# A change to a kernel

A Trainium2 kernel in raw Bass. Each change is traced through the code before it is run; then its result is given, and at the end why.

## The inputs

The reference program's inputs, by name, type and shape:

~~~text
L0_attn_x: float32 [4, 512, 128]
L0_attn_wq: float32 [1024, 128]
L0_attn_bq: float32 [1024]
L0_attn_wk: float32 [1024, 128]
L0_attn_bk: float32 [1024]
L0_attn_wv: float32 [1024, 128]
L0_attn_bv: float32 [1024]
L0_attn_wo: float32 [128, 1024]
L0_attn_bo: float32 [128]
L0_ffn_keys: float32 [16, 128]
L0_ffn_w1: float32 [16, 512, 128]
L0_ffn_b1: float32 [16, 512]
L0_ffn_w2: float32 [16, 128, 512]
L0_ffn_b2: float32 [16, 128]
L0_ffn_rw: float32 [16, 128]
L0_ffn_rb: float32 [16]
L0_c: float32 [4, 128]
L0_wmod: float32 [128, 768]
~~~

## The kernel

This version passes the check below. Parts that the changes do not touch are left out, as marked.

~~~python
import concourse.bass as bass
from concourse import mybir
from contextlib import ExitStack
B, S, E = 4, 512, 128
H, DH = 16, 64
HP = H * DH // 128
TOK = B * S
QT = S // 128
NX, F, TOPK = 16, 512, 4
FT = F // 128
UNITS = HP * B
# ... lines 12 to 25 stand in the diff
def slot_a(u, i):
    b, hp = divmod(u, HP)
# ... lines 28 to 34 stand in the diff
        return ("wo", b - 1, 1) if b else ("bvwo",)
    if hp == 5:
        return ("wo", b, 0)
    if b + 1 < B:
        return {0: ("ln1", b + 1), 2: ("v", b + 1, 0), 3: ("v", b + 1, 1), 4: ("v", b + 1, 2),
                6: ("v", b + 1, 3), 7: ("v", b + 1, 4)}[hp]
    return None
def slot_b(u, i):
    b, hp = divmod(u, HP)
    if i == 2 and b + 1 < B and hp in (3, 4, 6):
        return ("v", b + 1, {3: 5, 4: 6, 6: 7}[hp])
    if i == 0 and b and hp in (4, 5, 6):
        return ({4: "ln2", 5: "logit", 6: "count"}[hp], b - 1)
    if i == 0 and b == 0 and hp == 4:
        return ("logc",)
# ... lines 50 to 56 stand in the diff
    order = [("q", 0), ("k", 0), ("q", 1), ("k", 1)]
# ... lines 58 to 73 stand in the diff
    ds = bass.ds
    JOBS, JOB_AT, JOB_DONE = middle_counts()
    with ExitStack() as ctx:
        def sb(name, shape, dt=f32):
            return ctx.enter_context(nc.sbuf_tensor(name, shape, dt))
        def sem(name):
            return ctx.enter_context(nc.semaphore(name))
        b2_flat = nc.dram_tensor("b2_flat", (2, NX, E), f16).ap()
        xg = [nc.dram_tensor(f"xg{g}", (TILES * 128, ROW // 2), u32).ap() for g in range(GROUPS)]
        yk = [nc.dram_tensor(f"yk{g}", (ROWS + TILES * 128, E), f32).ap() for g in range(GROUPS)]
        x_tok = sb("x_tok", [128, B * QT, E])
        hb_words = sb("hb_words", [128, B, QT * ROW // 2], u32)
# ... lines 86 to 93 stand in the diff
        fw_flat = fw[:, :, :, :].rearrange("p x q f -> p (x q f)")
        at = [NX * 4 * F]
        def early(cols, dt=f32):
            words = cols if dt == f16 else 2 * cols
            at[0] -= words
# ... lines 99 to 105 stand in the diff
        zero = early(2 * E, f16)
        b2_raw = early(E)[0:NX, :]
        b2_hl = early(2 * E, f16)[0:NX, :].rearrange("x (n e) -> x n e", n=2)
        EARLY_EXPERT = at[0] // (4 * F)
        gate_a = sb("gate_a", [128, B, E])
        gate_b = sb("gate_b", [128, B, E])
# ... lines 112 to 118 stand in the diff
        bo_b = sb("bo_b", [128, E])
# ... lines 120 to 131 left out
        spread = tmp[:, 0, 0:QT * TOPK * NX].rearrange("p (t k x) -> p t k x", t=QT, k=TOPK)
# ... lines 133 to 148 stand in the diff
        rw_sb = sb("rw_sb", [128, NX])
# ... lines 150 to 157 left out
        logit = sb("logit", [128, QT, NX])
# ... lines 159 to 166 left out
        count = sb("count", [128, NX])
# ... lines 168 to 180 left out
        def late(cols, dt=f32):
            words = cols if dt == f32 else cols // 2
            part = vo[0][:, :, :, :].rearrange("p g i d -> p (g i d)")[:, end[0]:end[0] + words]
            end[0] += words
            return part if dt == f32 else part.bitcast(dt)
        xt = [late(2 * E, f16).rearrange("p (h t) -> p h t", h=2) for _ in range(XT)]
        meta = [late(2 * NX) for _ in range(XT)]
        b2_now = [late(E, f16)[0:2, :] for _ in range(4)]
# ... lines 189 to 220 stand in the diff
        keys_done, shifted, top_exp, w4_ready, taken_ready, slots_ready, owner_ready = (sem(n) for n in (
            "keys_done", "shifted", "top_exp", "w4_ready", "taken_ready", "slots_ready", "owner_ready"))
        b2_hi_done, b2_split, b2_out, b2_here = sem("b2_hi_done"), sem("b2_split"), sem("b2_out"), sem("b2_here")
        scattered = [sem(f"scattered{g}") for g in range(GROUPS)]
        ld_xt = [sem(f"ld_xt{n}") for n in range(XT)]
        up_mm, gelu_done, down_mm, y_ev = (sem(n) for n in (
# ... lines 227 to 238 left out
        def early_parts_used(engine):
            engine.wait_ge(cleared, 32 * GROUPS)
            engine.wait_ge(split_lo, 3)
# ... lines 242 to 248 stand in the diff
            def load_x(b):
                sp.dma_start(x_tok[:, b * QT:(b + 1) * QT, :],
                             x[b * S:(b + 1) * S, :].rearrange("(t p) e -> p t e", p=128)).then_inc(ld_x[b], 16)
            sp.dma_start(c_col[:, :], c_t).then_inc(ld_c, 16)
            load_x(0)
            sp.dma_start(ident[:, :], identity).then_inc(ld_wm, 16)
            sp.dma_start(wm, wmod.rearrange("p (m e) -> p m e", m=6)).then_inc(ld_wm, 16)
            sp.dma_start(w_raw[:, 0:2048], w_qkv[:, 0:2048]).then_inc(ld_wqk, 16)
# ... lines 257 to 266 stand in the diff
            sp.dma_start(rw_sb[:, :], rw_t).then_inc(ld_k, 16)
            sp.dma_start(rb_sb[:, :], rb_row).then_inc(ld_k, 16)
            sp.dma_start(tri_sb[:, :], tri).then_inc(ld_k, 16)
            sp.dma_start(num[:, :], numbers).then_inc(ld_k, 16)
# ... lines 271 to 280 left out
            for e in range(1, NX):
# ... lines 282 to 287 left out
                if e == EARLY_EXPERT:
# ... lines 289 to 295 stand in the diff
                if j == 0:
                    sp.wait_ge(scattered[g], 16 * 2 * QT * TOPK)
                if J >= XT:
                    sp.wait_ge(up_mm, J - XT + 1)
                part = xg[g][j * 128:(j + 1) * 128, :]
                sp.dma_start_transpose(out=xt[J % XT], in_=part[:, 0:E].bitcast(f16)).then_inc(ld_xt[J % XT], 16)
# ... lines 302 to 331 left out
        def _(pe):
# ... lines 333 to 387 left out
            def job_on_pe(job):
                kind = job[0]
                if kind in ("q", "k"):
# ... lines 391 to 401 stand in the diff
                        last = nc.tensor.transpose(bank[0][:, t * 128:(t + 1) * 128], tok_f32[:, t, :], ident[:, :])
                elif kind == "v":
                    if job[2] == 0:
                        pe.wait_ge(ln_lo, job[1] + 1)
                    last = v_product(job[1], job[2], bank[0][:, :])
                elif kind == "bvwo":
# ... lines 408 to 414 stand in the diff
                    mm(bank[0][:, 0:NX], ones[:, :], k_neg[:, :], start=True, stop=False)
# ... lines 416 to 432 stand in the diff
                        last = nc.tensor.transpose(bank[0][:, t * 128:(t + 1) * 128], tok_f32[:, t, :], ident[:, :])
                elif kind == "logit":
                    pe.wait_ge(mid_free, JOB_DONE[("ln2", job[1])])
                    for t in range(QT):
                        toks = slice(t * 128, (t + 1) * 128)
                        mm(bank[0][:, t * NX:(t + 1) * NX], h_f32[:, toks], k_w[:, :], start=True, stop=False)
                        last = mm(bank[0][:, t * NX:(t + 1) * NX], mid[:, toks], minus[:, :], start=False, stop=True)
                elif kind == "count":
# ... lines 441 to 447 left out
                    if second:
# ... lines 449 to 451 left out
                        for n in range(2 * QT):
                            last = mm(bank[0][:, QT * NX:(QT + 1) * NX], ones_h[:, :], taken[:, n // QT, n % QT, :],
                                      start=False, stop=n == 2 * QT - 1, skip_group_check=True)
                last.then_inc(mid_ready, 1)
# ... lines 456 to 475 stand in the diff
                    pe.wait_ge(exp_done, g * 2 + a + 1)
                    if g:
                        pe.wait_ge((pt_a, pt_b)[a], g)
                    for j in range(i + 1):
# ... lines 480 to 499 stand in the diff
                if u < UNITS:
                    scores(u, i)
# ... lines 502 to 519 stand in the diff
                    pe.wait_ge(gelu_done, (J - 2) * FT)
                for f in range(FT):
                    cols = slice(f * 128, (f + 1) * 128)
                    last = three(bank[4 + J % 3][:, cols], w1_now[J % 2][:, 0, cols], w1_now[J % 2][:, 1, cols],
                                 xt[J % XT][:, 0, :], xt[J % XT][:, 1, :])
                last.then_inc(up_mm, 1)
# ... lines 526 to 545 left out
        def _(act):
# ... lines 547 to 552 left out
            def ln_round(b):
                if b:
                    act.wait_ge(mid_free, JOB_DONE[("ln1", b)])
                else:
                    act.wait_ge(ln_f32, 1)
                A(h_hi(b), h_f32, ACT.Copy).then_inc(ln_hi, 1)
            def unscale(u, m):
                n = 2 * u + m
# ... lines 561 to 575 stand in the diff
            ln_round(0)
# ... lines 577 to 584 left out
            def first_values(k):
                act.wait_ge(v0_mm, k + 1)
                dst, src = v_out(0, k, bank[(7, 5, 1, 2, 3, 4, 6, 7)[k]][:, :])
                A(dst, src, ACT.Copy, scale=1.0 / WS).then_inc(v0_a, 1)
            act.wait_ge(consts, 1)
            act.wait_ge(wide_mm, 4)
# ... lines 591 to 623 stand in the diff
                    A(dst, src, ACT.Copy, scale=1.0 / WS).then_inc(mid_free, 1)
                elif kind == "ln2":
                    act.wait_ge(mid_ready, JOB_AT[job])
                    act.wait_ge(ln_lo, min(B, job[1] + 3))
                    A(h_f32, bank[0][:, :], ACT.Copy).then_inc(mid_free, 1)
                    A(mid[:, :], bank[0][:, :], ACT.Square).then_inc(mid_free, 1)
# ... lines 630 to 635 left out
            def expert_high(e):
# ... lines 637 to 639 left out
                A(fw[:, e, 0, :], stage[:, :], ACT.Copy, scale=WS).then_inc(fw_hi, 1)
# ... lines 641 to 647 stand in the diff
                    exps(u, i)
                if 0 <= g - LAG < STEPS:
# ... lines 650 to 668 stand in the diff
                if b and hp == 3 and i == 2:
# ... lines 670 to 672 left out
                if slot_b(u, i):
# ... lines 674 to 680 stand in the diff
                for f in range(FT):
                    cols = slice(f * 128, (f + 1) * 128)
                    A(g_f32[J % GR][:, cols], bank[4 + J % 3][:, cols], ACT.Gelu, bias=b1_now[J % 3][:, f:f + 1],
                      scale=1.0 / WS).then_inc(gelu_done, 1)
# ... lines 685 to 693 left out
        def _(dve):
            own = [0]
            def step(ins):
                own[0] += 1
                ins.then_inc(dve_own, 1)
                dve.wait_ge(dve_own, own[0])
# ... lines 700 to 743 left out
            v.tensor_tensor(h_lo(0), h_f32, h_hi(0), ALU.subtract).then_inc(ln_lo, 1)
            qkv_low(1)
            neighbours = [p ^ 1 for p in range(32)]
            def rotate(u, m):
                n = 2 * u + m
# ... lines 749 to 758 stand in the diff
            def first_values(k):
# ... lines 760 to 771 stand in the diff
            first_values(7)
# ... lines 773 to 802 stand in the diff
                    step(v.tensor_scalar(sign, gate, 0.0, 2.0, ALU.is_ge, ALU.mult))
                elif part == 1:
                    step(v.scalar_tensor_tensor(gate, gate, -1.0, gate, ALU.mult, ALU.max))
                elif part == 2:
                    step(v.tensor_scalar_max(gate, gate, 0.25))
                else:
# ... lines 809 to 818 stand in the diff
                                    ALU.mult, ALU.add).then_inc(mid_free, 1)
                elif kind == "v" and job[2] % 2 == 1:
                    dve.wait_ge(mid_ready, JOB_AT[job])
                    dst, src = v_out(job[1], job[2], bank[0][:, :])
                    v.tensor_scalar(dst, src, 1.0 / WS, None, ALU.mult).then_inc(mid_free, 1)
# ... lines 824 to 829 left out
                elif kind == "wo":
                    b, part = job[1:]
                    dve.wait_ge(mid_ready, JOB_AT[job])
                    src = bank[0][:, :].rearrange("p (i e) -> p i e", i=QT)
                    dst = mid[:, :].rearrange("p (i e) -> p i e", i=QT)
# ... lines 835 to 845 stand in the diff
                                logit_c[:, :].unsqueeze(1).broadcast_to([128, QT, NX]), ALU.add).then_inc(mid_free, 1)
            def choose(b):
                dve.wait_ge(mid_free, JOB_DONE[("logit", b)])
                for t in range(QT):
                    v.max(top[:, t, :], logit[:, t, :]).then_inc(dve_own, 1)
# ... lines 851 to 908 left out
            def prepare(hp, i):
# ... lines 910 to 921 left out
                    keep_size(1, i)
# ... lines 923 to 931 stand in the diff
                    statistics(b)
# ... lines 933 to 945 left out
                    place_rows(b // 2, i // 2)
# ... lines 947 to 957 stand in the diff
                    invert(u - 1)
                if 0 <= g - LAG < STEPS:
                    evacuate(g - LAG)
# ... lines 961 to 979 left out
                if b == 0:
# ... lines 981 to 993 stand in the diff
                t = g * 2 * QT + n
                dve.wait_ge(gates_kept, 2)
                dve.wait_ge(picked[n], 16 * (g + 1))
                total = mid[:, n % 4 * E:(n % 4 + 1) * E]
# ... lines 998 to 1001 left out
            def place_expert(J):
                g, j = divmod(J, TILES)
                if J == 0:
                    dve.wait_ge(fw_lo, NX)
# ... lines 1006 to 1012 stand in the diff
                v.tensor_copy(w1_now[J % 2], fw[:, ds(e, 1), 0:2, :].squeeze(1))
# ... lines 1014 to 1056 left out
        def _(pool):
            g = nc.gpsimd
            own = [0]
            def step(ins):
                own[0] += 1
                ins.then_inc(pool_own, 1)
                pool.wait_ge(pool_own, own[0])
            def rsqrt(ln, b):
                pool.wait_ge(consts, 2)
                pool.wait_ge(ln_var, LN_AT[(ln, b)])
# ... lines 1067 to 1082 stand in the diff
            every = [128, QT, E]
            def add_attention(b):
                pool.wait_ge(gates_kept, 1)
                pool.wait_ge(mid_free, JOB_DONE[("wo", b, 1)])
                part = mid[:, :].rearrange("p (t e) -> p t e", t=QT)
# ... lines 1088 to 1100 left out
            def send(group, n, k):
                t = group * 2 * QT + n
                if n == 0 and k == 0:
                    pool.wait_ge(cleared, 32 * GROUPS)
                if k == 0:
                    pool.wait_ge(slots_ready, 2 * group + n // QT + 1)
                    pool.wait_ge(row_lo, 2 * group + n // QT + 1)
                    pool.wait_ge(w4_ready, 2 * group + n // QT + 1)
                b, tile = divmod(t, QT)
                g.indirect_dma_start(out=xg[group], out_offset=bass.IndirectOffsetOnAxis(ap=slot[:, b, tile, k:k + 1], axis=0),
                                     in_=hb_words[:, b, tile * (ROW // 2):(tile + 1) * (ROW // 2)], in_offset=None).then_inc(scattered[group], 16)
# ... lines 1112 to 1118 left out
            pool.wait_ge(ld_b, 48)
# ... lines 1120 to 1126 stand in the diff
                    if b + 1 < B and (hp, m) == (0, 0):
# ... lines 1128 to 1134 left out
                    if u + 2 < UNITS:
                        rotated(u + 2, m)
                    if b and (hp, m) == (2, 1):
# ... lines 1138 to 1148 stand in the diff
            rows_low(B - 1)
# ... lines 1150 to 1157 left out
def kernel(**inputs):
# ... lines 1159 to 1165 left out
    laid = {
        "x": arr("L0_attn_x").reshape(TOK, E),
        "c_t": arr("L0_c").T,
        "wmod": arr("L0_wmod"),
        "w_qkv": np.concatenate([w.T for w in (wq, wk, wv)], axis=1),
        "b_qk": np.stack([v.reshape(HP, 128).T for v in (bq, bk)], axis=1),
# ... lines 1172 to 1190 left out
    freqs = np.arange(S, dtype=np.float32)[:, None] * (np.float32(1.0) / theta.astype(np.float32))[None, :]
    angle = np.concatenate([freqs, freqs], axis=1).astype(np.float64).T
    sign = np.where(np.arange(DH) % 2 == 0, -1.0, 1.0)[:, None]
# ... lines 1194 to 1200 stand in the diff
    for name, a in laid.items():
        a = np.ascontiguousarray(a)
# ... lines 1203 to 1208 left out
~~~

## The check

Each version is built for the chip and then run in the instruction-level simulator with its race detector on. The run must end, and the outputs must be finite and agree with the reference within bounds. A version can fail by a data race, a semaphore race, a deadlock, NaN or inf, wrong values, a read of memory that it has not written, or a refusal by the build. The simulator fills memory that was never written with NaN and refuses most reads of bytes that still belong to an earlier tile.

## Change 1, to the kernel above

~~~diff
--- before.py
+++ after.py
@@ -12,14 +12,15 @@
 STEPS = UNITS * QT
 WS = 16.0
 SCORE_SCALE = DH ** -0.5
+INV = 256.0
 EPS = 1e-5
 NEG = -1.0e30
-FAR = 3.0e38
 LAG = 3
 ROUND = float(2 ** 23)
 GROUPS = B // 2
 ROWS = 2 * S * TOPK
 TILES = ROWS // 128 + NX - 1
+PT_BLOCKS = 3 * (QT - 1) + QT
 XT, YR, GR = 8, 32, 4
 ROW = 2 * E + 4 * NX
 FLAG = 2
@@ -28,7 +29,7 @@
     if i == 0:
         return ("q", u + 2) if u + 2 < UNITS else None
     if i == 1:
-        return ("t", u - 2) if u >= 2 else None
+        return ("n", u - 2) if u >= 2 else None
     if i == 2:
         return ("k", u + 2) if u + 2 < UNITS else None
     if hp == 1:
@@ -50,7 +51,9 @@
     return None
 LN_ORDER = [(1, 0), (1, 1), (1, 2), (2, 0), (1, 3), (2, 1), (2, 2), (2, 3)]
 LN_AT = {key: n + 1 for n, key in enumerate(LN_ORDER)}
-TAIL = {0: ("t", UNITS - 1), 2: ("wo", B - 1, 1), 9: ("ln2", B - 1), 11: ("logit", B - 1), 13: ("count", B - 1)}
+TAIL = {0: ("n", UNITS - 1), 2: ("wo", B - 1, 1), 9: ("ln2", B - 1), 11: ("logit", B - 1), 13: ("count", B - 1)}
+SIN_ON_DVE = (0, 1) + tuple(range(UNITS - HP + 2, UNITS))
+SENDS = [0, 2, 3, 5, 6, 8, 9, 11, 12, 14, 15, 17, 18, 21, 25, 28, 32]
 GIVEN_FIRST = 8
 ADD_UP = 77
 def middle_counts():
@@ -58,16 +61,16 @@
     for u in range(UNITS):
         for i in range(QT):
             order += [job for job in (slot_a(u, i), slot_b(u, i)) if job]
-    order.append(("t", UNITS - 2))
+    order.append(("n", UNITS - 2))
     order += [TAIL[n] for n in sorted(TAIL)]
     at, done, total = {}, {}, 0
     for n, job in enumerate(order):
-        total += 2 if job[0] in ("t", "ln2") else 1
+        total += 2 if job[0] == "ln2" else 1
         at[job], done[job] = n + 1, total
     return order, at, done
 def adaln_block(nc, x, c_t, wmod, w_qkv, b_qk, bv_t, wo_t, bo_rows, keys_t, rw_t, rb_row, w12, b1_t, b2,
-                cos_sin, causal, identity, tri, numbers, spare, out):
-    f32, f16, u32 = mybir.dt.float32, mybir.dt.float16, mybir.dt.uint32
+                cos_sin, future, identity, tri, numbers, spare, out):
+    f32, f16, bf16, u32 = mybir.dt.float32, mybir.dt.float16, mybir.dt.bfloat16, mybir.dt.uint32
     ALU = mybir.AluOpType
     ACT = mybir.ActivationFunctionType
     AX = mybir.AxisListType
@@ -86,8 +89,7 @@
         hb = hb_words[:, :, :].bitcast(f16)
         w_hi = sb("w_hi", [128, 3, 1024], f16)
         w_lo = sb("w_lo", [128, 3, 1024], f16)
-        wo_hi = sb("wo_hi", [128, HP * E], f16)
-        wo_lo = sb("wo_lo", [128, HP * E], f16)
+        wo_sb = sb("wo_sb", [128, HP * E])
         vo = [sb(f"vo{n}", [128, HP, QT, 128]) for n in range(2)]
         fw = sb("fw", [128, NX, 4, F], f16)
         fw2 = fw[:, :, 2:4, :].rearrange("p x q f -> p x (q f)").bitcast(f32)
@@ -99,7 +101,7 @@
             part = fw_flat[:, at[0]:at[0] + words]
             return part if dt == f16 else part.bitcast(dt)
         w_raw = early(3 * 1024)
-        wo_raw = early(HP * E)
+        future_raw = early(128)
         bv_wide = early(HP * 128).rearrange("p (g e) -> p g e", g=HP)
         wm = early(6 * 128).rearrange("p (m e) -> p m e", m=6)
         silu_b = early(B * 128).rearrange("p (b e) -> p b e", b=B)
@@ -112,7 +114,9 @@
         scale_b = sb("scale_b", [128, B, E])
         shift_b = sb("shift_b", [128, B, E])
         ident = sb("ident", [128, 128])
-        mask = sb("mask", [128, S])
+        ident_b = sb("ident_b", [128, 128], bf16)
+        future_b = sb("future_b", [128, 128], bf16)
+        ident_h = sb("ident_h", [128, 128], f16)
         rope = sb("rope", [128, 2, S])
         bqk = sb("bqk", [128, 2, HP])
         bv_col = sb("bv_col", [128, HP])
@@ -133,16 +137,16 @@
         back_row = tmp[:, 0, QT * TOPK * NX:QT * (TOPK + 1) * NX].rearrange("p (t x) -> p t x", t=QT)
         mid = sb("mid", [128, S])
         raw = [sb(f"raw{m}", [128, S]) for m in range(2)]
-        rot_c = [sb(f"rot_c{m}", [128, S]) for m in range(2)]
         rot_s = [sb(f"rot_s{m}", [128, S]) for m in range(2)]
-        qk = sb("qk", [128, 2, 2, 2, S], f16)
+        qk = sb("qk", [128, 2, 2, S])
         p_sb = [[sb(f"p_sb{i}{a}", [128, (i + 1) * 128]) for a in range(2)] for i in range(QT)]
-        pt_sb = [[sb(f"pt_sb{s}{a}", [128, S]) for a in range(2)] for s in range(2)]
+        pt_sb = [sb(f"pt_sb{a}", [128, PT_BLOCKS, 128]) for a in range(2)]
         row_max = [sb(f"row_max{v}", [128, 2 * QT]) for v in range(2)]
         row_sum = [sb(f"row_sum{v}", [128, 2 * QT]) for v in range(2)]
-        row_inv = sb("row_inv", [128, QT, 2])
-        waited = sb("waited", [128, QT + 2])
-        ot = sb("ot", [128, 4, 2, S], f16)
+        row_inv = sb("row_inv", [128, 2 * QT])
+        inv_parts = sb("inv_parts", [128, 2, 2 * QT], f16)
+        waited = sb("waited", [128, 2])
+        ot = sb("ot", [128, 4, S])
         stage = sb("stage", [128, F])
         k_t = sb("k_t", [128, NX])
         k_w = sb("k_w", [128, NX])
@@ -189,32 +193,33 @@
         b2_rows = late(NX * E, f16).rearrange("p (x e) -> p x e", x=NX)
         assert end[0] <= HP * QT * 128
         w1_now = [p_sb[QT - 1][n][:, :].bitcast(f16).rearrange("p (q f) -> p q f", q=2) for n in range(2)]
-        w2_now = [pt_sb[n // 2][n % 2] for n in range(4)]
-        g_f32 = [rot_c[0], rot_c[1], rot_s[1], rot_s[0]]
+        w2_now = [pt_sb[n // 2][:, n % 2 * 4:n % 2 * 4 + 4, :].rearrange("p n d -> p (n d)") for n in range(4)]
+        g_f32 = [raw[0], raw[1], rot_s[1], rot_s[0]]
         y_all = vo[1][:, :, :, :].rearrange("p g i d -> p (g i d)")
         y_sb = [y_all[:, n * E:(n + 1) * E] for n in range(YR)]
-        ot_all = ot[:, :, :, :].rearrange("p n h s -> p (n h s)").bitcast(f32)
-        qk_all = qk[:, :, :, :, :].rearrange("p u m h s -> p (u m h s)").bitcast(f32)
+        ot_all = ot[:, :, :].rearrange("p n s -> p (n s)")
+        qk_all = qk[:, :, :, :].rearrange("p u m s -> p (u m s)")
         y_sel = [(ot_all, qk_all)[n // QT][:, n % QT * TOPK * E:(n % QT + 1) * TOPK * E].rearrange("p (k e) -> p k e", k=TOPK)
                  for n in range(2 * QT)]
-        bank = [ctx.enter_context(nc.psum_tensor(f"bank{n}", [128, 512], f32)) for n in range(8)]
+        bank = [ctx.enter_context(nc.psum_tensor(f"bank{n}", [128, 512], f32)) for n in range(4)]
+        pair = [ctx.enter_context(nc.psum_tensor(f"pair{n}", [128, 2, 512], f32)) for n in range(2)]
+        bank += [pair[n // 2][:, n % 2, :] for n in range(4)]
         ld_c, ld_wm, ld_k, ld_b, ld_bv = sem("ld_c"), sem("ld_wm"), sem("ld_k"), sem("ld_b"), sem("ld_bv")
         ld_wv, ld_wqk, ld_wo = sem("ld_wv"), sem("ld_wqk"), sem("ld_wo")
         ld_x = [sem(f"ld_x{b}") for b in range(B)]
-        consts, zeroed, cleared = sem("consts"), sem("zeroed"), sem("cleared")
+        consts, zeroed, cleared, bias_scaled, masks_here = (sem(n) for n in (
+            "consts", "zeroed", "cleared", "bias_scaled", "masks_here"))
         silu_e, silu_v, mod_mm, mod_ev, wide_mm, wide_ev = (sem(n) for n in (
             "silu_e", "silu_v", "mod_mm", "mod_ev", "wide_mm", "wide_ev"))
         split_hi, split_lo, dve_own, pool_own = sem("split_hi"), sem("split_lo"), sem("dve_own"), sem("pool_own")
         ln_var, ln_rstd, ln_xn, ln_tr, ln_f32, ln_hi, ln_lo = (sem(n) for n in (
             "ln_var", "ln_rstd", "ln_xn", "ln_tr", "ln_f32", "ln_hi", "ln_lo"))
         v0_mm, v0_a, v0_v = sem("v0_mm"), sem("v0_a"), sem("v0_v")
-        bv_here, wo_hi_done, wo_lo_done, gates_kept = (sem(n) for n in (
-            "bv_here", "wo_hi_done", "wo_lo_done", "gates_kept"))
+        bv_here, gates_kept = sem("bv_here"), sem("gates_kept")
         mid_ready, mid_free = sem("mid_ready"), sem("mid_free")
-        swapped, sin_done, cos_done, rot_sum, qk_hi_done, qk_lo_done = (sem(n) for n in (
-            "swapped", "sin_done", "cos_done", "rot_sum", "qk_hi_done", "qk_lo_done"))
-        score_mm, masked, exp_done, pt_mm, pt_a, pt_b, pv_mm, o_inv, o_ev = (sem(n) for n in (
-            "score_mm", "masked", "exp_done", "pt_mm", "pt_a", "pt_b", "pv_mm", "o_inv", "o_ev"))
+        swapped, sin_done, cos_done, rot_sum = sem("swapped"), sem("sin_done"), sem("cos_done"), sem("rot_sum")
+        score_mm, maxed, exp_done, pt_mm, pt_a, pt_b, pv_mm, o_inv = (sem(n) for n in (
+            "score_mm", "maxed", "exp_done", "pt_mm", "pt_a", "pt_b", "pv_mm", "o_inv"))
         fw_ld, fw_hi, fw_lo, fw2_ld = sem("fw_ld"), sem("fw_hi"), sem("fw_lo"), sem("fw2_ld")
         half_sum, gated, added = sem("half_sum"), sem("gated"), sem("added")
         tok_norm, tok_scaled, tok_ready, row_hi, row_lo = sem("tok_norm"), sem("tok_scaled"), sem("tok_ready"), sem("row_hi"), sem("row_lo")
@@ -242,7 +247,7 @@
             engine.wait_ge(b2_out, 16)
             engine.wait_ge(wide_mm, 4)
             engine.wait_ge(mid_free, JOB_DONE[("bvwo",)])
-            engine.wait_ge(wo_lo_done, 1)
+            engine.wait_ge(masks_here, 3)
         block = ctx.enter_context(nc.Block())
         @block.sync
         def _(sp):
@@ -257,10 +262,10 @@
             sp.dma_start(rope[:, :, :], cos_sin).then_inc(ld_b, 16)
             sp.dma_start(bqk[:, :, :], b_qk).then_inc(ld_b, 16)
             sp.dma_start(w_raw[:, 2048:3072], w_qkv[:, 2048:3072]).then_inc(ld_wv, 16)
-            sp.dma_start(mask[:, :], causal).then_inc(ld_b, 16)
+            sp.dma_start(future_raw, future).then_inc(ld_b, 16)
             sp.dma_start(bv_col[:, :], bv_t).then_inc(ld_bv, 16)
             sp.dma_start(bo_b[:, :], bo_rows).then_inc(ld_bv, 16)
-            sp.dma_start(wo_raw, wo_t).then_inc(ld_wo, 16)
+            sp.dma_start(wo_sb[:, :], wo_t).then_inc(ld_wo, 16)
             for b in range(1, B):
                 load_x(b)
             sp.dma_start(k_t[:, :], keys_t).then_inc(ld_k, 16)
@@ -289,7 +294,7 @@
                     early_parts_used(sp)
                 if e >= EARLY_EXPERT:
                     sp.dma_start(fw2[:, e, :], w12[e, :, F:2 * F]).then_inc(fw2_ld, 16)
-            sp.wait_ge(mid_free, JOB_DONE[("t", 3 * HP - 1)])
+            sp.wait_ge(mid_free, JOB_DONE[("n", 3 * HP - 1)])
             sp.dma_start(b2_rows[0:2, :, :], b2_flat).then_inc(b2_here, 16)
             def load_tile(J):
                 g, j = divmod(J, TILES)
@@ -391,11 +396,14 @@
                     project(job[1], "qk".index(kind))
                     return
                 take_bank(job)
-                if kind == "t":
-                    u = job[1]
-                    pe.wait_ge(o_ev, u + 1)
+                if kind == "n":
+                    pe.wait_ge(o_inv, job[1] + 1)
                     for i in range(QT):
-                        last = nc.tensor.transpose(bank[0][:, i * 128:(i + 1) * 128], vo[u // HP % 2][:, u % HP, i, :], ident[:, :])
+                        for part in range(2):
+                            for a in range(2):
+                                last = mm(bank[0][a * 64:a * 64 + 64, i * 128:(i + 1) * 128],
+                                          inv_parts[:, part, 2 * i + a:2 * i + a + 1].broadcast_to([128, DH]),
+                                          ident_h[:, :], start=part == 0, stop=part == 1, skip_group_check=True)
                 elif kind == "ln1":
                     pe.wait_ge(ln_xn, job[1] + 1)
                     for t in range(QT):
@@ -408,7 +416,7 @@
                     pe.wait_ge(bv_here, 1)
                     pe.wait_ge(ld_wo, 16)
                     for hp in range(HP):
-                        last = mm(bank[0][:, 0:E], bv_wide[:, hp, :], wo_raw[:, hp * E:(hp + 1) * E],
+                        last = mm(bank[0][:, 0:E], bv_wide[:, hp, :], wo_sb[:, hp * E:(hp + 1) * E],
                                   start=hp == 0, stop=hp == HP - 1)
                 elif kind == "logc":
                     pe.wait_ge(keys_done, 2)
@@ -416,17 +424,13 @@
                     last = mm(bank[0][:, 0:NX], ones[0:1, :], rb_sb[0:1, :], start=False, stop=True)
                 elif kind == "wo":
                     b, part = job[1:]
-                    pe.wait_ge(wo_lo_done, 1)
                     heads = range(part * 4, part * 4 + 4)
-                    pe.wait_ge(mid_free, JOB_DONE[("t", b * HP + part * 4 + 3)])
+                    pe.wait_ge(mid_free, JOB_DONE[("n", b * HP + part * 4 + 3)])
                     for i in range(QT):
                         toks = slice(i * 128, (i + 1) * 128)
                         for hp in heads:
-                            cols = slice(hp * E, (hp + 1) * E)
-                            for k, (o_part, w_part) in enumerate(((0, wo_hi), (0, wo_lo), (1, wo_hi))):
-                                last = mm(bank[0][:, toks], ot[:, hp % 4, o_part, toks], w_part[:, cols],
-                                          start=i == 0 and hp % 4 == 0 and k == 0, stop=hp % 4 == 3 and k == 2,
-                                          skip_group_check=True)
+                            last = mm(bank[0][:, toks], ot[:, hp % 4, toks], wo_sb[:, hp * E:(hp + 1) * E],
+                                      start=i == 0 and hp % 4 == 0, stop=hp % 4 == 3, skip_group_check=True)
                 elif kind == "ln2":
                     pe.wait_ge(tok_ready, job[1] + 1)
                     for t in range(QT):
@@ -456,20 +460,21 @@
             def scores(u, i):
                 g = u * QT + i
                 if i == 0:
-                    pe.wait_ge(qk_lo_done, u * 2 + 2)
+                    pe.wait_ge(rot_sum, u * 2 + 2)
                 if g >= 2:
-                    pe.wait_ge(masked, 2 * g - 2)
+                    pe.wait_ge(exp_done, 2 * g - 2)
                 elif g == 0:
                     pe.wait_ge(v0_a, 4)
                     pe.wait_ge(v0_v, 4)
+                    pe.wait_ge(masks_here, 3)
                 n = (i + 1) * 128
-                for k, (q_part, k_part) in enumerate(((0, 0), (0, 1), (1, 0))):
-                    for a in range(2):
-                        rows = slice(a * 64, a * 64 + 64)
-                        last = mm(bank[4 + (i % 2) * 2 + a][:, 0:n], qk[rows, u % 2, 0, q_part, i * 128:(i + 1) * 128],
-                                  qk[rows, u % 2, 1, k_part, 0:n], start=k == 0, stop=k == 2)
-                        if k == 2:
-                            last.then_inc(score_mm, 1)
+                for a in range(2):
+                    rows = slice(a * 64, a * 64 + 64)
+                    mm(pair[i % 2][:, a, 0:n], qk[rows, u % 2, 0, i * 128:(i + 1) * 128], qk[rows, u % 2, 1, 0:n],
+                       start=True, stop=False, skip_group_check=True)
+                for a in range(2):
+                    last = mm(pair[i % 2][:, a, n - 128:n], ident_b[:, :], future_b[:, :], start=False, stop=True, skip_group_check=True)
+                last.then_inc(score_mm, 1)
             def transposes(g):
                 i = g % QT
                 for a in range(2):
@@ -480,20 +485,20 @@
                         last = nc.tensor.transpose(bank[2 + a][:, j * 128:(j + 1) * 128],
                                                    p_sb[i][a][:, j * 128:(j + 1) * 128], ident[:, :])
                     last.then_inc(pt_mm, 1)
-            def values(g):
-                u, i = divmod(g, QT)
+            def values(u):
                 b, hp = divmod(u, HP)
-                pe.wait_ge(pt_a, g + 1)
-                pe.wait_ge(pt_b, g + 1)
-                if i == 0 and u:
-                    pe.wait_ge(o_ev, u)
-                if i == 0 and hp == 0 and b:
+                pe.wait_ge(pt_a, (u + 1) * QT)
+                pe.wait_ge(pt_b, (u + 1) * QT)
+                if u:
+                    pe.wait_ge(mid_free, JOB_DONE[("n", u - 1)])
+                if hp == 0 and b:
                     pe.wait_ge(mid_free, JOB_DONE[("v", b, 4)])
-                for a in range(2):
-                    for j in range(i + 1):
-                        last = mm(bank[1][:, i * 128 + a * 64:i * 128 + a * 64 + 64],
-                                  pt_sb[i % 2][a][:, j * 128:(j + 1) * 128],
-                                  vo[b % 2][:, hp, j, a * 64:a * 64 + 64], start=j == 0, stop=j == i)
+                if hp == 4 and b:
+                    pe.wait_ge(mid_free, JOB_DONE[("v", b, 7)])
+                for j in range(QT):
+                    for a in range(2):
+                        last = mm(bank[1][a * 64:a * 64 + 64, j * 128:S], vo[b % 2][:, hp, j, a * 64:a * 64 + 64],
+                                  pt_sb[a][:, 4 * j:3 * j + QT, :], start=j == 0, stop=j == QT - 1, skip_group_check=True)
                 last.then_inc(pv_mm, 1)
             for g in range(STEPS + QT):
                 u, i = divmod(g, QT)
@@ -502,18 +507,16 @@
                     if slot_a(u, i):
                         job_on_pe(slot_a(u, i))
                 elif i == 1:
-                    job_on_pe(("t", UNITS - 2))
-                if i == 1 and g - LAG - 2 >= 0:
-                    values(g - LAG - 2)
+                    job_on_pe(("n", UNITS - 2))
+                if i == 3 and u:
+                    values(u - 1)
                 if 0 <= g - LAG < STEPS:
                     transposes(g - LAG)
-                if i > 0 and g - LAG - 1 >= 0:
-                    values(g - LAG - 1)
                 if u < UNITS and slot_b(u, i):
                     job_on_pe(slot_b(u, i))
             def up(J):
                 if J == 0:
-                    pe.wait_ge(masked, 2 * STEPS)
+                    pe.wait_ge(exp_done, 2 * STEPS)
                 pe.wait_ge(expert_here, J + 1)
                 pe.wait_ge(ld_xt[J % XT], 16 * (J // XT + 1))
                 if J >= 3:
@@ -561,15 +564,10 @@
                 if n >= 2:
                     act.wait_ge(rot_sum, n - 1)
                 elif n == 0:
-                    act.wait_ge(ld_b, 48)
+                    act.wait_ge(bias_scaled, 1)
                 act.wait_ge(mid_ready, JOB_AT[("qk"[m], u)])
                 A(raw[m][:, :], bank[0][:, :], ACT.Identity, bias=bqk[:, m, u % HP:u % HP + 1],
-                  scale=1.0 / WS).then_inc(mid_free, 1)
-            def qk_round(u, m):
-                act.wait_ge(rot_sum, u * 2 + m + 1)
-                if u >= 2:
-                    act.wait_ge(score_mm, (u - 1) * 2 * QT)
-                A(qk[:, u % 2, m, 0, :], rot_c[m][:, :], ACT.Copy).then_inc(qk_hi_done, 1)
+                  scale=(-SCORE_SCALE / WS, 1.0 / WS)[m]).then_inc(mid_free, 1)
             def v_out(b, k, src):
                 t, part = divmod(k, 2)
                 return vo[b % 2][:, part * 4:part * 4 + 4, t, :], src.rearrange("p (g d) -> p g d", g=4)
@@ -591,33 +589,28 @@
             A(scale_b[:, :, :], bank[3][:, :].rearrange("p (b e) -> p b e", b=B), ACT.Identity, bias=ones[:, 0:1]).then_inc(wide_ev, 1)
             A(shift_b[:, :, :], bank[4][:, :].rearrange("p (b e) -> p b e", b=B), ACT.Copy).then_inc(wide_ev, 1)
             first_values(0)
-            qk_round(0, 0)
             first_values(2)
             unscale(1, 0)
-            qk_round(0, 1)
             first_values(4)
-            qk_round(1, 0)
             unscale(1, 1)
             first_values(6)
             def exps(u, i):
                 n = (i + 1) * 128
+                act.wait_ge(maxed, u * QT + i + 1)
+                if u:
+                    act.wait_ge(pt_mm, 2 * ((u - 1) * QT + i + 1))
                 for a in range(2):
                     k = 2 * i + a
-                    act.wait_ge(masked, u * 8 + k + 1)
-                    A(p_sb[i][a][:, 0:n], p_sb[i][a][:, 0:n], ACT.Exp, bias=row_max[u % 2][:, k:k + 1], scale=-1.0,
+                    A(p_sb[i][a][:, 0:n], pair[i % 2][:, a, 0:n], ACT.Exp, bias=row_max[u % 2][:, k:k + 1], scale=-1.0,
                       accum_out=row_sum[u % 2][:, k:k + 1]).then_inc(exp_done, 1)
             def evacuate(g):
                 i = g % QT
                 act.wait_ge(pt_mm, g * 2 + 1)
-                n = (i + 1) * 128
-                A(pt_sb[i % 2][0][:, 0:n], bank[2][:, 0:n], ACT.Copy).then_inc(pt_a, 1)
+                A(pt_sb[0][:, i:4 * i + 1:3, :], bank[2][:, 0:(i + 1) * 128].rearrange("p (j k) -> p j k", k=128), ACT.Copy).then_inc(pt_a, 1)
             def job_on_act(job):
                 kind = job[0]
                 if kind in ("q", "k"):
                     unscale(job[1], "qk".index(kind))
-                elif kind == "t":
-                    act.wait_ge(mid_ready, JOB_AT[job])
-                    A(ot[:, job[1] % 4, 0, :], bank[0][:, :], ACT.Copy).then_inc(mid_free, 1)
                 elif kind == "v" and job[2] % 2 == 0:
                     act.wait_ge(mid_ready, JOB_AT[job])
                     dst, src = v_out(job[1], job[2], bank[0][:, :])
@@ -641,7 +634,7 @@
             for g in range(STEPS + QT):
                 u, i = divmod(g, QT)
                 b, hp = divmod(u, HP)
-                job = slot_a(u, i) if u < UNITS else ("t", UNITS - 2) if i == 1 else None
+                job = slot_a(u, i) if u < UNITS else ("n", UNITS - 2) if i == 1 else None
                 if job:
                     job_on_act(job)
                 if i and u < UNITS:
@@ -650,19 +643,12 @@
                     evacuate(g - LAG)
                 if i == 0 and u < UNITS:
                     exps(u, i)
-                if i == 3 and u + 2 < UNITS:
-                    qk_round(u + 2, 0)
-                if i == 1 and u + 1 < UNITS:
-                    qk_round(u + 1, 1)
                 if u >= UNITS:
                     continue
                 if i == 3 and u % 2 == 0:
                     expert_high(u // 2)
                 if b + 1 < B and hp == 1 and i == 0:
                     ln_round(b + 1)
-                if b == 0 and hp == 2 and i == 0:
-                    act.wait_ge(ld_wo, 16)
-                    A(wo_hi[:, :], wo_raw, ACT.Copy, scale=WS).then_inc(wo_hi_done, 1)
                 if b == 0 and hp == 6 and i == 0:
                     act.wait_ge(ld_k, 16 * 7)
                     A(b2_hl[:, 0, :], b2_raw[:, :], ACT.Copy, scale=WS).then_inc(b2_hi_done, 1)
@@ -674,7 +660,7 @@
                     job_on_act(slot_b(u, i))
             def gelu(J):
                 if J == 0:
-                    act.wait_ge(qk_lo_done, 2 * UNITS)
+                    act.wait_ge(rot_sum, 2 * UNITS)
                 if J >= GR:
                     act.wait_ge(down_mm, J - GR + 1)
                 act.wait_ge(up_mm, J + 1)
@@ -749,10 +735,11 @@
                 if n >= 2:
                     dve.wait_ge(rot_sum, n - 1)
                 dve.wait_ge(mid_free, JOB_DONE[("qk"[m], u)])
-                v.memset(waited[:, QT + m:QT + m + 1], 0.0)
+                v.memset(waited[:, m:m + 1], 0.0)
                 v.stream_shuffle(rot_s[m][:, :], raw[m][:, :], neighbours).then_inc(swapped, 1)
-                dve.wait_ge(swapped, n + 1)
-                v.tensor_tensor(rot_s[m][:, :], rot_s[m][:, :], rope[:, 1, :], ALU.mult).then_inc(sin_done, 1)
+                if u in SIN_ON_DVE:
+                    dve.wait_ge(swapped, n + 1)
+                    v.tensor_tensor(rot_s[m][:, :], rot_s[m][:, :], rope[:, 1, :], ALU.mult).then_inc(sin_done, 1)
             def v_out(b, k, src):
                 t, part = divmod(k, 2)
                 return vo[b % 2][:, part * 4:part * 4 + 4, t, :], src.rearrange("p (g d) -> p g d", g=4)
@@ -760,12 +747,17 @@
                 dve.wait_ge(v0_mm, k + 1)
                 dst, src = v_out(0, k, bank[(7, 5, 1, 2, 3, 4, 6, 7)[k]][:, :])
                 v.tensor_scalar(dst, src, 1.0 / WS, None, ALU.mult).then_inc(v0_v, 1)
+            dve.wait_ge(ld_wm, 32)
             dve.wait_ge(ld_b, 48)
+            v.tensor_scalar(bqk[:, 0, :], bqk[:, 0, :], -SCORE_SCALE, None, ALU.mult).then_inc(bias_scaled, 1)
             rotate(0, 0)
             qkv_low(2)
             rotate(0, 1)
             first_values(1)
             first_values(3)
+            v.tensor_copy(ident_b[:, :], ident[:, :]).then_inc(masks_here, 1)
+            v.tensor_copy(future_b[:, :], future_raw).then_inc(masks_here, 1)
+            v.tensor_scalar(ident_h[:, :], ident[:, :], 1.0 / INV, None, ALU.mult).then_inc(masks_here, 1)
             rotate(1, 0)
             first_values(5)
             rotate(1, 1)
@@ -773,30 +765,21 @@
             v.memset(minus[:, :], -1.0).then_inc(consts, 1)
             v.memset(ones_h[:, :], 1.0).then_inc(consts, 1)
             v.memset(part_h[:, :], 1.0 / WS).then_inc(consts, 1)
-            def mask_and_max(u, i):
-                n = (i + 1) * 128
-                dve.wait_ge(score_mm, u * 8 + 2 * i + 2)
-                v.memset(waited[:, i:i + 1], 0.0)
-                for a in range(2):
-                    k = 2 * i + a
-                    v.tensor_tensor_reduce(out=p_sb[i][a][:, 0:n], in0=bank[4 + (i % 2) * 2 + a][:, 0:n],
-                                           in1=mask[:, S - n:S], scale=-SCORE_SCALE, scalar=FAR, op0=ALU.add,
-                                           op1=ALU.min, accum_out=row_max[u % 2][:, k:k + 1]).then_inc(masked, 1)
+            def take_max(u, i):
+                dve.wait_ge(score_mm, u * QT + i + 1)
+                v.tensor_reduce(row_max[u % 2][:, 2 * i:2 * i + 2], pair[i % 2][:, :, 0:(i + 1) * 128],
+                                axis=AX.X, op=ALU.min).then_inc(maxed, 1)
             def evacuate(g):
                 i = g % QT
                 dve.wait_ge(pt_mm, g * 2 + 2)
-                n = (i + 1) * 128
-                v.tensor_copy(pt_sb[i % 2][1][:, 0:n], bank[3][:, 0:n]).then_inc(pt_b, 1)
+                v.tensor_copy(pt_sb[1][:, i:4 * i + 1:3, :], bank[3][:, 0:(i + 1) * 128].rearrange("p (j k) -> p j k", k=128)).then_inc(pt_b, 1)
             def invert(u):
                 dve.wait_ge(exp_done, u * 8 + 8)
-                v.reciprocal(row_inv[:, :, :], row_sum[u % 2][:, :].rearrange("p (i a) -> p i a", a=2)).then_inc(o_inv, 1)
-            def output(u):
-                b, hp = divmod(u, HP)
-                dve.wait_ge(o_inv, u + 1)
-                dve.wait_ge(pv_mm, u * QT + QT)
-                v.tensor_tensor(vo[b % 2][:, hp, :, :].rearrange("p i (a d) -> p i a d", a=2),
-                                bank[1][:, :].rearrange("p (i a d) -> p i a d", i=QT, a=2),
-                                row_inv[:, :, :].unsqueeze(3).broadcast_to([128, QT, 2, DH]), ALU.mult).then_inc(o_ev, 1)
+                step(v.reciprocal(row_inv[:, :], row_sum[u % 2][:, :]))
+                if u:
+                    dve.wait_ge(mid_ready, JOB_AT[("n", u - 1)])
+                step(v.tensor_scalar(inv_parts[:, 0, :], row_inv[:, :], INV, None, ALU.mult))
+                v.scalar_tensor_tensor(inv_parts[:, 1, :], row_inv[:, :], INV, inv_parts[:, 0, :], ALU.mult, ALU.subtract).then_inc(o_inv, 1)
             def keep_size(n, part):
                 gate, sign = (gate_a, gate_b)[n][:, :, :], mid[:, :].rearrange("p (b e) -> p b e", b=B)
                 if part == 0:
@@ -809,10 +792,10 @@
                     v.scalar_tensor_tensor(gate, sign, -1.0, gate, ALU.add, ALU.mult).then_inc(gates_kept, 1)
             def job_on_dve(job):
                 kind = job[0]
-                if kind == "t":
-                    slot_n = job[1] % 4
-                    dve.wait_ge(mid_free, JOB_DONE[job] - 1)
-                    v.tensor_tensor(ot[:, slot_n, 1, :], bank[0][:, :], ot[:, slot_n, 0, :], ALU.subtract).then_inc(mid_free, 1)
+                if kind == "n":
+                    dve.wait_ge(mid_ready, JOB_AT[job])
+                    dve.wait_ge(pv_mm, job[1] + 1)
+                    v.tensor_tensor(ot[:, job[1] % 4, :], bank[1][:, :], bank[0][:, :], ALU.mult).then_inc(mid_free, 1)
                 elif kind == "ln1":
                     dve.wait_ge(mid_ready, JOB_AT[job])
                     v.tensor_scalar(h_f32, bank[0][:, :], mod_t[:, 1, job[1]:job[1] + 1], mod_t[:, 0, job[1]:job[1] + 1],
@@ -835,11 +818,10 @@
                     if part == 0:
                         if b:
                             dve.wait_ge(added, b)
-                        v.scalar_tensor_tensor(dst, src, 1.0 / WS, bo_b[:, :].unsqueeze(1).broadcast_to([128, QT, E]),
-                                               ALU.mult, ALU.add).then_inc(mid_free, 1)
+                        v.tensor_tensor(dst, src, bo_b[:, :].unsqueeze(1).broadcast_to([128, QT, E]), ALU.add).then_inc(mid_free, 1)
                     else:
                         dve.wait_ge(mid_free, JOB_DONE[("wo", b, 0)])
-                        v.scalar_tensor_tensor(dst, src, 1.0 / WS, dst, ALU.mult, ALU.add).then_inc(mid_free, 1)
+                        v.tensor_tensor(dst, src, dst, ALU.add).then_inc(mid_free, 1)
             def take_logits(b):
                 dve.wait_ge(mid_ready, JOB_AT[("logit", b)])
                 v.tensor_tensor(logit[:, :, :], bank[0][:, 0:QT * NX].rearrange("p (t x) -> p t x", t=QT),
@@ -923,9 +905,6 @@
                 if hp == 7 and i == 0:
                     dve.wait_ge(b2_hi_done, 1)
                     v.scalar_tensor_tensor(b2_hl[:, 1, :], b2_raw[:, :], WS, b2_hl[:, 0, :], ALU.mult, ALU.subtract).then_inc(b2_split, 1)
-                if hp == 3 and i == 3:
-                    dve.wait_ge(wo_hi_done, 1)
-                    v.scalar_tensor_tensor(wo_lo[:, :], wo_raw, WS, wo_hi[:, :], ALU.mult, ALU.subtract).then_inc(wo_lo_done, 1)
             def follow(b, hp, i):
                 if hp == 2 and i == 3:
                     dve.wait_ge(added, b + 1)
@@ -947,11 +926,9 @@
             for g in range(STEPS + QT):
                 u, i = divmod(g, QT)
                 b, hp = divmod(u, HP)
-                if i == 0 and u >= 2:
-                    output(u - 2)
                 if u < UNITS:
-                    mask_and_max(u, i)
-                job = slot_a(u, i) if u < UNITS else ("t", UNITS - 2) if i == 1 else None
+                    take_max(u, i)
+                job = slot_a(u, i) if u < UNITS else ("n", UNITS - 2) if i == 1 else None
                 if job:
                     job_on_dve(job)
                 if i == 2 and u:
@@ -981,13 +958,12 @@
                     prepare(hp, i)
                 else:
                     follow(b - 1, hp, i)
-            output(UNITS - 1)
             def output_rows(J):
                 dve.wait_ge(down_mm, J + 1)
                 if J >= YR:
                     dve.wait_ge(given[J % YR], 16 * (J // YR))
                 elif J == 0:
-                    dve.wait_ge(mid_free, JOB_DONE[("t", UNITS - 1)])
+                    dve.wait_ge(mid_free, JOB_DONE[("n", UNITS - 1)])
                 v.tensor_scalar(y_sb[J % YR], bank[2 + J % 2][:, 0:E], gate_now[:, J % YR:J % YR + 1], None,
                                 ALU.mult).then_inc(y_ev, 1)
             def add_up(g, n):
@@ -1006,7 +982,7 @@
                     dve.wait_ge(fw2_ld, 16 * NX)
                     dve.wait_ge(b2_here, 16)
                     dve.wait_ge(pt_mm, 2 * STEPS)
-                    dve.wait_ge(pv_mm, STEPS)
+                    dve.wait_ge(pv_mm, UNITS)
                 e = experts[J] = dve.value_load(owner[0:1, g, j:j + 1], min_val=0, max_val=NX - 1)
                 if J >= 2:
                     dve.wait_ge(up_mm, J - 1)
@@ -1067,16 +1043,15 @@
                 g.tensor_tensor(rstd[:, :], var_e[:, :], half[:, :], ALU.pow).then_inc(ln_rstd, 1)
             def rotated(u, m):
                 n = 2 * u + m
-                if n >= 2:
-                    pool.wait_ge(qk_lo_done, n - 1)
-                pool.wait_ge(mid_free, JOB_DONE[("qk"[m], u)])
-                g.tensor_tensor(rot_c[m][:, :], raw[m][:, :], rope[:, 0, :], ALU.mult).then_inc(cos_done, 1)
+                pool.wait_ge(swapped, n + 1)
+                if u not in SIN_ON_DVE:
+                    g.tensor_tensor(rot_s[m][:, :], rot_s[m][:, :], rope[:, 1, :], ALU.mult).then_inc(sin_done, 1)
+                g.tensor_tensor(raw[m][:, :], raw[m][:, :], rope[:, 0, :], ALU.mult).then_inc(cos_done, 1)
+                if u >= 2:
+                    pool.wait_ge(score_mm, (u - 1) * QT)
                 pool.wait_ge(cos_done, n + 1)
                 pool.wait_ge(sin_done, n + 1)
-                g.tensor_tensor(rot_c[m][:, :], rot_c[m][:, :], rot_s[m][:, :], ALU.add).then_inc(rot_sum, 1)
-            def rotated_low(u, m):
-                pool.wait_ge(qk_hi_done, 2 * u + m + 1)
-                g.tensor_tensor(qk[:, u % 2, m, 1, :], rot_c[m][:, :], qk[:, u % 2, m, 0, :], ALU.subtract).then_inc(qk_lo_done, 1)
+                g.tensor_tensor(qk[:, u % 2, m, :], raw[m][:, :], rot_s[m][:, :], ALU.add).then_inc(rot_sum, 1)
             def tokens_low(b):
                 pool.wait_ge(ln_hi, b + 1)
                 g.tensor_tensor(h_lo(b), h_f32, h_hi(b), ALU.subtract).then_inc(ln_lo, 1)
@@ -1120,7 +1095,6 @@
             for u in range(2):
                 for m in range(2):
                     rotated(u, m)
-                    rotated_low(u, m)
             for u in range(UNITS):
                 b, hp = divmod(u, HP)
                 for m in range(2):
@@ -1138,11 +1112,9 @@
                         rsqrt(2, b - 1)
                     if b and (hp, m) == (3, 0):
                         rows_low(b - 1)
-                    if u + 2 < UNITS:
-                        rotated_low(u + 2, m)
                     if b == B - 1:
-                        for k in range(2):
-                            send(0, hp, 2 * m + k)
+                        for job in range(*SENDS[2 * hp + m:2 * hp + m + 2]):
+                            send(0, job // TOPK, job % TOPK)
             add_attention(B - 1)
             rsqrt(2, B - 1)
             scale_tokens(B - 1)
@@ -1194,7 +1166,7 @@
     table = np.stack([np.cos(angle), np.sin(angle) * sign], axis=1)
     laid["cos_sin"] = np.concatenate([table, table], axis=0).astype(np.float32)
     query, key = np.arange(128)[:, None], np.arange(128)[None, :]
-    laid["causal"] = np.concatenate([np.zeros((128, S - 128)), np.where(key > query, NEG, 0.0)], axis=1).astype(np.float32)
+    laid["future"] = np.where(key > query, -NEG, 0.0).astype(np.float32)
     laid["identity"] = np.eye(128, dtype=np.float32)
     nc = bacc.Bacc("TRN2", target_bir_lowering=False, num_devices=1)
     arrays, aps = {}, {}
~~~

### Trace

1. Hunks in order.
 - Constants: `INV`, `PT_BLOCKS = 3*3+4 = 13`, `FAR` gone. Slot i == 1 becomes `("n", u-2)`; `TAIL`, `SIN_ON_DVE`, `SENDS` are set; an "n" job counts 1 in `mid_free`.
 - Buffers: `wo_hi/wo_lo` become `wo_sb`, `wo_raw` becomes `future_raw`, and `ident_b`, `future_b`, `ident_h` are added. `rot_c` is removed, `qk` is f32, `pt_sb` is [128,13,128], `inv_parts` is added, `ot` is f32.
 - PSUM: banks 0-3 plus `pair[0..1]` (banks 4-7).
 - Semaphores: `masked` becomes `maxed`; `o_ev`, `qk_hi_done` and `qk_lo_done` are removed; `bias_scaled` and `masks_here` are added.
 - PE: n, wo, scores, values. ACT: unscale, exps, evacuate. DVE: sin, masks, take_max, invert, n, wo. Pool: rotated and sends.

2. PSUM layout. Four banks of 2 KiB plus two pairs of 4 KiB give 16 KiB. `bank[4]`=pair0,0, `bank[5]`=pair0,1, `bank[6]`=pair1,0, `bank[7]`=pair1,1. `bank[n]` for n ≥ 4 is now an AP, so `bank[4][:, :]` slices on. The old scores used bank 4+(i%2)*2+a, the same places.

3. SBUF space, in bytes per partition. Removed: wo_hi+wo_lo 4096, mask 2048, rot_c 4096, pt_sb 8192, waited 16. Added: wo_sb 4096, ident_b, future_b and ident_h 768, pt_sb 2*13*128*4 = 13312, inv_parts 32. `qk` was 2*2*2*512*2 = 8192 and is now 2*2*512*4 = 8192; `ot` is 8192 either way. The net is about -240, so space does not grow.

4. Early region. `wo_raw` used 1024 f32 columns and `future_raw` uses 128. That moves `at[0]` up by 2*896 = 1792 words, less than one expert (2048), and `EARLY_EXPERT` floors. `early_parts_used` waits for `masks_here` 3, which covers the reader of `future_raw`. `b2_raw` and the rest are covered by retained waits. `wo_sb` is no longer early.

5. Scores. For g=0 each a does a matmul with start on its own bank (K=64 rows at 0 or 64, f32), then ident_b × future_b accumulates at columns n-128..n, on bits the first product set. `out[q,k]` receives future[q,k] = +1e30 for k>q. Since q was scaled by -SCORE_SCALE, the scores are negated; min gives the negated max, and Exp(scale=-1, bias=min) = exp(s-max). Masked: exp(-1e30+...) = 0. The identity as lhsT is symmetric. Could the two row tiles collide? a=0 and a=1 use different banks. The following mask matmul covers all rows and writes the same bank as an earlier row tile. The pages state that MATMULs complete in program order and warn only about different row tiles in one bank at the same time: a row tile at rows 64..127 writing pair[.,1], then a full-array product on pair[.,1].

6. bf16 1e30 is finite and representable. The sum with a score stays finite. Is the q bias scaled too? `bqk[:,0,:]` is multiplied by -SCORE_SCALE, while ACT's scale is -SCORE_SCALE/WS. ACT waits on `bias_scaled` at n=0, and DVE waits `ld_b` 48 first. `ld_b` receives three increments (rope, bqk, future_raw), so 48 means all landed. The in-place write of `bqk` therefore precedes every read. m=1 is untouched.

7. Could `bias_scaled` deadlock? DVE issues it before `rotate(0,0)`, which waits `mid_free` from ACT. The preceding `first_values(k)` is only defined there. Its `ld_wm` wait of 32 matches two increments, identity and wm. No cycle appears.

8. `masks_here`: three DVE increments after `first_values(3)`. PE at g=0 needs 3. These come after `rotate(0,1)`, which needs ACT unscale(0,1), already before. PE's first `values` and "n" jobs follow scores, so `ident_h` is ready. `first_values(1)` and (3) need `v0_mm`, produced before scores.

9. Bank release. Scores g waits `exp_done >= 2g-2`: the exps of step g-2 end at 2(g-1) = 2g-2. The max of g-2 precedes its exps through `maxed`. Steps 0 and 1 use banks 4..7, last used by `first_values` 3..7 with indices (7,5,1,2,3,4,6,7): k=0 bank 7, k=1 bank 5, k=5 bank 4, k=6 bank 6, k=7 bank 7. g=0 waits `v0_a` 4 and `v0_v` 4, covering all, and g=1 follows on the same queue.

10. exps(u,i) writes p_sb[i][a] and previously relied on DVE waiting. It now waits `pt_mm >= 2((u-1)QT+i+1)`, exactly the transposes of the prior unit's step i. `row_sum[u%2]` is read by invert(u-2), which DVE issues at unit u-1, i=2. Does exps(u,0) wait for it? It waits `maxed` u*4+1, which DVE issues after invert(u-2)'s waited step, so it is ordered. `row_max[u%2]` at take_max(u,i) overwrites what exps(u-2,i) read: score_mm of u*4+i+1 implies exp_done 2g-2, which covers it.

11. PE loop deadlock check. At g, scores(g) waits exps g-2. Exps g-2 need maxed g-2 and pt_mm for (u-1) steps, transposes of g-2-4 = g-6, issued at loop g-3. Fine. At i=1 the job "n" u-2 waits `o_inv >= u-1`; invert(u-2) is issued by DVE at unit u-1, i=2. `values(u-1)` at u, i=3 waits `pt_a >= 4u`, steps through 4u-1; transposes of 4u-1 occur at loop g=4u+2 (i=2), before. It also waits `mid_free` of n(u-2), performed in loop u, i=1, needing pv_mm ≥ u-1 from values(u-2) at unit u-1. Good.

12. `pt_sb` overwrite. Unit u's evacuate of step (u,0) happens at loop 4u+3, i=3, where ACT waits pt_mm for it. PE issues values(u-1) in that iteration before transposes(g-3) = step (u,0). MATMULs complete in order, so pt_mm implies values(u-1) has finished. That closes the WAR.

13. Index layout. Step i writes blocks i, i+3, ..., 4i by slice i:4i+1:3, i+1 blocks: i=0 {0}, i=1 {1,4}, i=2 {2,5,8}, i=3 {3,6,9,12}. Block (i,j)=i+3j. values j reads 4j:3j+4: j=0 0..3, j=1 4..6 (i=1..3), j=2 8..9, j=3 12. All match, and columns j*128:512 have 4-j blocks. Output is [64 of d, q], on partitions a*64. Accumulation: j=0 start covers all 512 columns, separate quadrants per a. Right.

14. The n product: lhsT is inv_parts [128 rows q, broadcast 64 columns], rhs ident_h/256: out[d,q] = inv[q]*256/256. For each i, start at part=0 clears the bank's bits in the a quadrants. Pairs run part 0 a0, a1, then part 1 a0, a1, accumulating in the same columns before the next i's start. So no partial sum is lost. Row sum is ≥ 1 because the max gives exp(0), so inv*256 ≤ 256, and at least 0.5: f16 normal. 1/256 is exact.

15. `inv_parts` rewrite waits `mid_ready` of n(u-1) in invert(u), at DVE loop u+1, i=2; PE issues n(u-1) at loop u+1, i=1, and DVE's own job runs there first. For `invert(UNITS-1)` at u=UNITS, n(UNITS-2) is the i=1 job. The final n(UNITS-1) is in TAIL. `step` closes the reads after row_inv; row_inv rewrite against the last scalar_tensor_tensor of the prior unit is on DVE many instructions earlier, with intervening waits on its consumer through o_inv.

16. DVE n job reads bank 1 and bank 0, both PSUM inputs in one `tensor_tensor`: `v.tensor_tensor(ot[:, job[1] % 4, :], bank[1][:, :], bank[0][:, :], ALU.mult)`. Is this legal? The Trainium skill's PSUM page says a VectorE instruction may take at most one tensor input from PSUM; given two, trn2 reads the second as zeros and reports no error. The old output read bank 1 with SBUF row_inv. On the chip, ot would be zero. Whether the build refuses it or the simulator models it is not stated; the page's "no error" concerns the chip. The check is in the simulator, so this rests on unprinted behaviour.

17. The remaining access: `ot` slot reuse. n(u) writes slot u%4 last read by wo of unit u-4; wo(b,0) sits at hp 5 while n(b*8+4) lands at u=b*8+6, and take_bank orders bank 0 use. wo part 1 at the next hp 1, i=3, needs n(b*8+7) in that unit's i=1; fine. n(8b+8) follows at hp 2.

18. Pool: `rotated` writes raw in place after `swapped`, unscale waits `rot_sum n-1` for n-2. rot_s similarly. qk WAR waits score_mm (u-1)*4. PE needs rot_sum 2u+2. `SENDS` has 17 entries; hp 7, m 1 slices [15:17] = 28, 32, giving 32 jobs in all, with n=0,k=0 first. hp 0 sends n=0 in both jobs, n=7 last, in order. Slots for n≥4 wait `slots_ready` 2, from DVE.

19. Experts: `w2_now` uses 8 of 13 blocks, after pv_mm UNITS; g_f32 on raw waits rot_sum 2*UNITS. `ot` and `qk` as y_sel keep f32 sizes 2048.

20. Everything in order, numerics and sync close, except step 16. That access violates a stated hardware rule on every run; as forecast, either the build refuses the operands or the zeros reach the output. A refusal is met first if the builder checks it, and zeros would give wrong values otherwise. The rule is written as silent, yet a simulator computing both operands plainly would pass. The rest of the code is careful, and step 16 is the riskiest line.

Verdict before the run: the build refuses it (chance of passing: 50 in 100).

### Result

The version was refused by the build.

~~~text
AssertionError: tensor_tensor: in0 and in1 cannot both be in PSUM; an instruction reads at most one non-scalar input from PSUM (copy one to SBUF first)
  line 1178, in kernel: adaln_block(nc, out=out, **aps)
  line 679, in adaln_block: @block.vector
  line 933, in _: job_on_dve(job)
  line 798, in job_on_dve: v.tensor_tensor(ot[:, job[1] % 4, :], bank[1][:, :], bank[0][:, :], ALU.mult).then_inc(mid_free, 1)
~~~

## Trying a fix

Step 16 names this fault: the message's `in0` is `bank[1]` and `in1` is `bank[0]`, both in PSUM. The repair stages `bank[0]` in the `ot` slot through `step`. The patch also orders `sin_done`: at n=52 the DVE increment could otherwise satisfy Pool's wait for 52 before Pool's own (25,1) multiply lands.

~~~diff
--- before.py
+++ after.py
@@ -739,4 +739,6 @@
                 v.stream_shuffle(rot_s[m][:, :], raw[m][:, :], neighbours).then_inc(swapped, 1)
                 if u in SIN_ON_DVE:
+                    if n:
+                        dve.wait_ge(sin_done, n)
                     dve.wait_ge(swapped, n + 1)
                     v.tensor_tensor(rot_s[m][:, :], rot_s[m][:, :], rope[:, 1, :], ALU.mult).then_inc(sin_done, 1)
@@ -795,6 +797,7 @@
                 if kind == "n":
                     dve.wait_ge(mid_ready, JOB_AT[job])
+                    step(v.tensor_copy(ot[:, job[1] % 4, :], bank[0][:, :]))
                     dve.wait_ge(pv_mm, job[1] + 1)
-                    v.tensor_tensor(ot[:, job[1] % 4, :], bank[1][:, :], bank[0][:, :], ALU.mult).then_inc(mid_free, 1)
+                    v.tensor_tensor(ot[:, job[1] % 4, :], bank[1][:, :], ot[:, job[1] % 4, :], ALU.mult).then_inc(mid_free, 1)
                 elif kind == "ln1":
                     dve.wait_ge(mid_ready, JOB_AT[job])
~~~

The multiply now has one PSUM input, and `step` orders the copy before its read. `mid_ready` follows the earlier `wo` products on PE, so the slot is free. No space is added. The `sin_done` wait needs a Pool multiply whose shuffle DVE has already issued, so a cycle is unlikely. The remaining risk is a fault in the later DVE or Pool code, or in the run itself, which the refusal hid. Chance of passing: 72 in 100.

The patched version passed the check.

The run confirms that with `bank[0]` staged in the `ot` slot the build accepts the multiply and the check passes; the patched version was not run on a chip. This cures the fault for the check and keeps the change. It costs DVE a copy and a wait per "n" job. No run tested the `sin_done` hunk alone, so its need is not proven; by the printed lines only n = 52 needs it, and the other waits are covered by DVE's own increments.

## Why change 1 failed

The Trainium skill's PSUM page limits a VectorE instruction to one tensor input from PSUM, and the build enforces that limit. In the first kernel `output(u)` multiplied the PSUM values by `row_inv`, which lies in SBUF.

The `sin_done` hunk rests on a second rule. An increment that a wait did not count is safe when it is ordered after the wait, or after the increments that the wait counted. Before the change DVE alone incremented `sin_done`, so its increments were ordered among themselves.

On a chip. The build refuses this version, so no program exists and nothing reaches a chip.

The trace in hindsight. Step 16 decided it: it quoted the line and the one-PSUM-input rule. It left open whether the builder enforces the rule; the message settles that it does.

Step 20 is false in "numerics and sync close". Step 18 never examined `sin_done`, which both DVE and Pool increment. With `SIN_ON_DVE` = 0, 1, 26 to 31, `rotate(26, 0)` has n = 52, and of Pool's rotation work it is held back only to `rot_sum` 51, so Pool's sine for n = 51 may still be in flight. By the printed waits that is a semaphore race. No run showed it: the build stopped the failing version first, and the patched version already had the added wait.

Step 9 is loose where it says that banks 4 to 7 were last used by `first_values` 3 to 7: by the printed tuple the last users are k = 5, 1, 6 and 7, and k = 3 and 4 use banks 2 and 3. Its conclusion stands, because the waits on `v0_a` 4 and `v0_v` 4 cover all eight.

The counts of -240 bytes and 1792 words recount correctly.

To carry over. When a change moves an operand of a VectorE instruction from SBUF to PSUM, check the memory of both tensor inputs of that instruction. When part of the work moves to another engine, also check which engines increment each semaphore.
